# A change to a kernel

A Trainium2 kernel in raw Bass. Each change is traced through the code before it is run; then its result is given, and at the end why.

## The inputs

From the reference program:

~~~python
kernel_name = 'mk_macaron_d2_jaxref_r8_5182d2'
~~~

The reference program's inputs, by name, type and shape:

~~~text
L0_attn_hidden_states: float32 [2, 1024, 256]
L0_attn_Wq: float32 [256, 256]
L0_attn_Wk: float32 [256, 256]
L0_attn_Wv: float32 [256, 256]
L0_attn_Wo: float32 [256, 256]
L0_ffn_proj1: float32 [1024, 256]
L0_ffn_proj1_bias: float32 [1024]
L0_ffn_proj2: float32 [256, 1024]
L0_ffn_proj2_bias: float32 [256]
L0_ffn_gate_w: float32 [256, 8]
L1_attn_Wq: float32 [2048, 256]
L1_attn_Wk: float32 [512, 256]
L1_attn_Wv: float32 [512, 256]
L1_attn_Wo: float32 [256, 2048]
L1_attn_bo: float32 [256]
L1_ffn_W1: float32 [6, 1024, 256]
L1_ffn_B1: float32 [6, 1024]
L1_ffn_W2: float32 [6, 256, 1024]
L1_ffn_B2: float32 [6, 256]
L1_ffn_LN_G: float32 [5, 256]
L1_ffn_LN_B: float32 [5, 256]
~~~

## The kernel

This version passes the check below. Parts that the changes do not touch are left out, as marked.

~~~python
from contextlib import ExitStack
import concourse.bass as bass
import numpy as np
from concourse import mybir
from concourse.alu_op_type import AluOpType as ALU
PART = 128
BATCH, SEQ, DIM = 2, 1024, 256
TOKENS = BATCH * SEQ
HIDDEN = 1024
BLOCKS = 6
CHUNK = 512
CHUNKS = TOKENS // CHUNK
TILES = TOKENS // PART
TPC = CHUNK // PART
KD = DIM // PART
HT = HIDDEN // PART
EPS = 1e-5
HEADS = 16
HD0 = DIM // HEADS
HD1 = 128
KV1 = 4
GROUP = 4
GROUPS = BATCH * HEADS // GROUP
QT = SEQ // PART
# ... lines 25 to 35 left out
HROW = PART // 2
VW = HD0 + 1
V_W = 4 * KD * DIM
P_STEPS = 3
# ... lines 40 to 46 stand in the diff
PRE = (0, 1, 3)
def build(nc, a):
    f32, f32r, i32, bf16 = mybir.dt.float32, mybir.dt.float32r, mybir.dt.int32, mybir.dt.bfloat16
    ACT = mybir.ActivationFunctionType
    AX = mybir.AxisListType
    ctx = ExitStack()
    with ctx:
        def sb(name, shape, dt=f32, stack=ctx):
            return stack.enter_context(nc.sbuf_tensor(name, shape, dt))
        def sem(name):
            return ctx.enter_context(nc.semaphore(name))
        x = sb("x", [PART, TILES, DIM])
        xT = sb("xT", [PART, 2, KD, TOKENS], f32r)
# ... lines 60 to 63 left out
        rows = sb("rows", [PART, 1 + 2 * BLOCKS, DIM])
# ... lines 65 to 87 left out
        att = ExitStack()
# ... lines 89 to 92 left out
        v_sb = sb("v_sb", [PART, 2, QT, HD1], f32r, att)
        w_o1 = sb("w_o1", [PART, 2, GROUP * DIM], f32r, att)
        p_lo = sb("p_lo", [PART, P_AT(4)], f32, att)
        p_hi = sb("p_hi", [PART, P_AT(8) - P_AT(4)], f32, att)
        pT = sb("pT", [PART, 2, PT_SLOTS, CHUNK], f32r, att)
# ... lines 98 to 127 stand in the diff
        y_ps = ps[:, YPS:YPS + 2, :].rearrange("p b (t e) -> p (b t) e", e=DIM)
        in_loaded = sem("in_loaded")
        lnb_loaded = sem("lnb_loaded")
        tab_ready = sem("tab_ready")
# ... lines 132 to 139 left out
        mm2_done = sem("mm2_done")
# ... lines 141 to 146 left out
        aff_done = sem("aff_done")
        xTh_done = sem("xTh_done")
        xT_ready = sem("xT_ready")
# ... lines 150 to 154 left out
        att_tab = sem("att_tab")
        ident_ready = sem("ident_ready")
        a_loaded = sem("a_loaded")
        a_high = sem("a_high")
        a_low = sem("a_low")
        proj_ready = sem("proj_ready")
        rope_term = sem("rope_term")
        rope_taken = sem("rope_taken")
        rope_sum = sem("rope_sum")
        rope_high = sem("rope_high")
        rope_low = sem("rope_low")
        v_ready = sem("v_ready")
        v_taken = sem("v_taken")
        v_ones = sem("v_ones")
        k_ones = sem("k_ones")
# ... lines 170 to 194 left out
        rope_stored = [sem(f"rope_stored_{s}") for s in range(2)]
# ... lines 196 to 200 left out
        def phase(k):
            p = Phase()
            p.k, p.blocks, p.l1 = k, FFN_BLOCKS[k], FFN_BLOCKS[k] > 1
            p.g0, p.n0 = CHUNKS * sum(FFN_BLOCKS[:k]), sum(FFN_BLOCKS[:k])
            p.pre = k in PRE
            p.s0 = p.g0 + CHUNKS * sum(j in PRE for j in range(k + 1))
            p.entries = sum(j in PRE for j in range(k + 1))
            p.norms0 = p.s0 - (CHUNKS - 1) * p.entries
            if k == 3:
                p.s0, p.norms0 = p.s0 - EARLY, p.norms0 + 1
            p.tab = 1 if p.l1 else 0
            p.xb0 = CHUNKS * BLOCKS if k == 3 else 0
            p.last = "final" if k == 3 else "last"
            return p
# ... lines 215 to 237 left out
        def tail(p):
            return (p.g0 + CHUNKS * p.blocks - 1, p.s0 + CHUNKS * p.blocks - 1, CHUNKS - 1,
                    p.blocks - 1, (p.n0 + p.blocks - 1) % 2, p.last)
        def positive(v):
            return not isinstance(v, int) or v > 0
        def wait(e, semaphore, v):
            if positive(v):
                e.wait_ge(semaphore, v)
# ... lines 246 to 252 left out
        def pe_transpose_chunk(pe, s):
            pe.wait_ge(xn_ready, s + 1)
            wait(pe, aff_done, s)
            for k in range(KD):
                for t in range(TPC):
                    last = nc.tensor.transpose(ps[:, TPS + k, t * PART:(t + 1) * PART],
                                               xn[:, t, k * PART:(k + 1) * PART], ident[:])
            last.then_inc(tr_ready, 1)
        def pe_step(pe, p, at, prev):
# ... lines 262 to 268 left out
            def mm1(j):
                wait(pe, gelu_done, HT * g + j + 1 - 4)
                first = True
                for wp, xp in PARTS:
                    for k in range(KD):
# ... lines 274 to 278 left out
                        first = False
# ... lines 280 to 294 left out
        def pe_second(pe, at, j):
            g, s, c, blk, par, kind = at
            pe.wait_ge(low_done, HT * g + j + 1)
            for t in range(TPC):
                if j == 0 and t % 2 == 0:
                    wait(pe, y_free, 2 * g - 1 + t // 2)
                for n, (hp, wp) in enumerate(PARTS):
                    last = nc.tensor.matmul(
                        y_ps[:, t, :], hid[:, hp, j % 4, t * PART:(t + 1) * PART],
                        w[par][:, wp, 1, j * DIM:(j + 1) * DIM],
                        start=j == 0 and n == 0 and t % 2 == 0, stop=j == HT - 1 and n == 2,
                        skip_group_check=True)
                if j == HT - 1 and t == 1:
# ... lines 308 to 314 stand in the diff
            if p.last != "final":
                pe_transpose_chunk(pe, tail(p)[1])
        def act_affine(act, s, c, row):
            wait_apart(act, (tr_ready, s + 1),
                       (xT_ready, s))
            for k in range(KD):
                last = nc.scalar.activation(xTf[:, k, :], ps[:, TPS + k, :], ACT.Identity,
                                            bias=bT[:, bass.ds(row * KD + k, 1)],
                                            scale=gT[:, bass.ds(row * KD + k, 1)])
            last.then_inc(aff_done, 1)
            wait_apart(act, (aff_done, s + 1))
            nc.scalar.activation(xT[:, 0, :, bass.ds(c * CHUNK, CHUNK)], xTf[:], ACT.Copy)\
                .then_inc(xTh_done, 1)
        def act_step(act, p, at, prev):
            g, s, c, blk, par, kind = at
            def gelu(j):
                wait_apart(act, (hid_ready, HT * g + j + 1),
                           (low_done, HT * g + j + 1 - 4))
                nc.scalar.activation(gel[:, j % 4, :], ps[:, HPS + j % 4, :], ACT.Gelu,
                                     bias=b1[:, bass.ds((p.tab + blk) * HT + j, 1)]).then_inc(gelu_done, 1)
            def high(j):
                act.wait_ge(gelu_done, HT * g + j + 1)
                wait(act, mm2_done, HT * g + j + 1 - 4)
                nc.scalar.activation(hid[:, 0, j % 4, :], gel[:, j % 4, :], ACT.Copy).then_inc(round_done, 1)
            for j in range(HT + 1):
                if j < HT:
                    gelu(j)
                if j >= 1:
# ... lines 343 to 348 stand in the diff
                    act_affine(act, prev[1], prev[2], prev[3] + 1 if prev[5] == "inner" else 0)
        NORM_LINKS = 14
        def dve_take(dve, p, at):
            g, s, c, blk, par, kind = at
            tiles = bass.ds(c * TPC, TPC)
            if p.l1:
                dve.wait_ge(xb_ready, p.xb0 + CHUNKS * blk + c + 1)
            for bank in range(2):
                two = slice(2 * bank, 2 * bank + 2)
                if p.l1:
                    add = xb[:, bass.ds(c * TPC + 2 * bank, 2), :]
                else:
                    add = rows[:, B2_0:B2_0 + 1, :].broadcast_to([PART, 2, DIM])
                if bank == 0:
                    dve.wait_ge(y_half, g + 1)
                else:
                    dve.wait_ge(mm2_done, HT * g + HT)
                nc.vector.tensor_tensor(rb[:, two, :], y_ps[:, two, :], add, ALU.add).then_inc(y_free, 1)
            dve.wait_ge(y_free, 2 * g + 2)
            if kind != "inner":
                nc.vector.scalar_tensor_tensor(x[:, tiles, :], rb[:], 0.5, x[:, tiles, :], ALU.mult, ALU.add)\
                    .then_inc(x_updated, 1)
                wait_apart(dve, (x_updated, CHUNKS * p.k + c + 1))
        def dve_norm(dve, s, c, inner, xb_made, before, chunks=1, early=False):
# ... lines 373 to 381 left out
            tiles = TPC * chunks
# ... lines 383 to 417 left out
        def dve_low_input(dve, s, c):
            dve.wait_ge(xTh_done, s + 1)
            chunk = bass.ds(c * CHUNK, CHUNK)
            nc.vector.tensor_tensor(xT[:, 1, :, chunk], xTf[:], xT[:, 0, :, chunk].bitcast(f32),
                                    ALU.subtract).then_inc(xT_ready, 1)
        def dve_step(dve, p, at, prev):
            g, s, c, blk, par, kind = at
            def low(j):
                dve.wait_ge(round_done, HT * g + j + 1)
                nc.vector.tensor_tensor(hid[:, 1, j % 4, :], gel[:, j % 4, :],
                                        hid[:, 0, j % 4, :].bitcast(f32), ALU.subtract).then_inc(low_done, 1)
# ... lines 429 to 433 left out
            if prev is not None and prev[5] != "final":
                parts = dve_norm(dve, prev[1], prev[2], prev[5] == "inner", xb_before(p, prev),
                                 prev[1] - p.s0 + p.norms0)
            for j in range(HT):
                low(j)
                if late and (c == 0 or j == 0):
# ... lines 440 to 445 stand in the diff
                    dve_take(dve, p, prev)
                if 2 <= j < 6:
                    for part in parts[:2 if j >= 4 else 1]:
                        part()
# ... lines 450 to 460 left out
        def dve_entry(dve, p):
# ... lines 462 to 465 left out
            for part in parts[:-CHUNKS]:
                part()
            for c in range(CHUNKS + 1):
                if c < CHUNKS:
                    parts[c - CHUNKS]()
                if c > 0:
# ... lines 472 to 485 stand in the diff
        def pool_residual(pool, c):
            nc.gpsimd.tensor_tensor(xb[:, bass.ds(c * TPC, TPC), :], xn[:], rows[:, B2_1:B2_1 + 1, :]
                                    .broadcast_to([PART, TPC, DIM]), ALU.add).then_inc(xb_ready, 1)
        def pool_xb(pool, s, c, blk, scaled):
            wait_apart(pool, (xn_ready, s + 1))
            tiles = bass.ds(c * TPC, TPC)
            def row(r):
# ... lines 493 to 563 left out
        def in_order(engine, heads, first=0, last=GROUP, closing=None):
# ... lines 565 to 655 left out
        def a1_piece(part, which, h=0, k=0):
# ... lines 657 to 781 left out
        def dve_att(dve, i1):
# ... lines 783 to 791 left out
            def low(h, m):
                q0 = key_tile(m)[2]
# ... lines 794 to 813 left out
            def add_head(h, r):
# ... lines 815 to 818 left out
                for t in range(2):
                    dst = x[:, bass.ds(b * QT + 2 * r + t, 1), :].rearrange("p o e -> p (o e)")
# ... lines 821 to 824 left out
            def early(h, n):
# ... lines 826 to 828 left out
                nc.vector.tensor_tensor(xT[:, 1, k, cols], ps[:, MISC_PS, :], xT[:, 0, k, cols].bitcast(f32),
                                        ALU.subtract).then_inc(misc_free, 1)
# ... lines 831 to 837 left out
        def pool_split_a1(pool, i, first, pieces=range(10)):
            wait_apart(pool, (w1_loaded, 16 * (i + 1)))
            for piece in pieces:
                tile, at = (w_kvq, piece) if piece < 6 else (w_o1, piece - 6)
                cols = slice(at * DIM, (at + 1) * DIM)
                if not first:
                    wait_apart(pool, (misc_ready, A1_MISC * (i - 1) + last_use(piece)))
                nc.gpsimd.tensor_copy(tile[:, 0, cols], a1_raw[:, piece, :]).then_inc(w1_high, 1)
# ... lines 846 to 946 stand in the diff
                    sp.wait_ge(t_ready, T_GROUP * (g - 2))
                b, first = g // GROUP, g % GROUP * GROUP
                for a in range(2):
# ... lines 950 to 956 stand in the diff
                sp.wait_ge(ring_free, RING.index(("N", g)) + 1)
# ... lines 958 to 982 stand in the diff
                load_maxima(g)
                if 1 <= g < GROUPS - 2:
                    load_heads(g + 2)
        TILE_STEPS = [(qc, kt) for qc in range(2) for kt in range(4 * qc + 4)]
        ROW_STEPS = [(3, 0), (2, 0), (1, 0), (0, 0), (7, 1), (6, 1), (5, 1), (4, 1), (4, 0), (5, 0), (6, 0), (7, 0)]
        T_GROUP = 2 * len(TILE_STEPS)
        AHEAD, AV_LAG = 8, 1
        RING_PS = (4, 5, 7)
        AV0_PS = 6
        def plan_a0():
            todo, last_t = [], T_GROUP * GROUPS
            def rows_of(j):
                g, (u, p) = j // T_GROUP, divmod(j % T_GROUP, 2)
                todo.append(("U", g, u, p))
                if j % T_GROUP == T_GROUP - 1:
# ... lines 998 to 1004 stand in the diff
                j = T_GROUP + AHEAD + 2 * i + half
                if j < last_t:
                    rows_of(j)
                elif j == last_t + 1:
                    todo.append(("N", GROUPS - 1))
            for i in range(steps + AV_LAG):
# ... lines 1011 to 1013 left out
                if i >= AV_LAG:
                    g, s = divmod(i - AV_LAG, len(TILE_STEPS))
                    todo.append(("A", g, s))
                    qc, kt = TILE_STEPS[s]
# ... lines 1018 to 1034 left out
        def run_a0(todo):
            for word in PLAN:
                if word[0] in todo:
                    todo[word[0]](*word[1:])
        def tile_step(s):
            qc, kt = TILE_STEPS[s]
            q0 = max(0, kt - 4 * qc) * PART
            return qc, kt, q0, CHUNK - q0, kt >= 4 * qc
        def row_step(u):
            qt, kc = ROW_STEPS[u]
# ... lines 1045 to 1048 left out
        def pe_attend_a0(pe):
            def ring(item):
                n, bank = ring_bank(item)
                wait(pe, ring_free, n - 2)
                return bank
            def causal(a, dst, turned, part):
                rows64 = slice(a * HROW, (a + 1) * HROW)
# ... lines 1056 to 1071 stand in the diff
                        last[a] = causal(a, dst[a][:, width - PART:width], 0, part)
                for a in range(2):
                    last[a].then_inc(ring_ready, 1)
# ... lines 1075 to 1088 stand in the diff
                        last = causal(a, dst[a], 1, part)
                last.then_inc(t_ready, 1)
            def weighted(g, s):
# ... lines 1092 to 1097 stand in the diff
                    mine = slice(32 * h, 32 * h + 32)
# ... lines 1099 to 1105 stand in the diff
                dst = ring(("N", g))
                pe.wait_ge(max_joined, g + 1)
                nc.tensor.transpose(dst[:, 0:PART], nmx[:, g % 2, :], ident[:]).then_inc(ring_ready, 1)
            def turn_context(g, qc):
                dst = ring(("C", g, qc))
# ... lines 1111 to 1115 left out
            def turn_back(b, k, half):
                dst = ring(("E", b, k, half))
                pe.wait_ge(ring_free, RING.index(("C", GROUP * b + GROUP - 1, 1)) + 1)
# ... lines 1119 to 1122 left out
            def output(b, r):
                dst = ring(("O", b, r))
                pe.wait_ge(ring_free, RING.index(("E", b, 1, 1)) + 1)
                pe.wait_ge(a_low, 4)
                first = True
                for t in range(2):
                    tok = slice((2 * r + t) * PART, (2 * r + t + 1) * PART)
                    for cp, wp in PARTS:
                        for k in range(KD):
                            last = nc.tensor.matmul(dst[:, t * DIM:(t + 1) * DIM], ctxT0[:, cp, k, tok],
                                                    w_o[:, wp, k * DIM:(k + 1) * DIM], start=first,
# ... lines 1134 to 1147 stand in the diff
                if g:
                    act.wait_ge(ring_ready, RING.index(("C", g - 1, qc)) + 1)
                nc.scalar.activation(ctx_raw[:, qc, :], ps[:, AV0_PS, :], ACT.Copy).then_inc(ctx_taken, 1)
            def high_maxima(g):
# ... lines 1152 to 1155 left out
                nc.scalar.activation(nmT[:, g % 2, 0, :], src[0:GROUP * QT, 0:PART], ACT.Copy).then_inc(ring_high, 1)
            def high_context(b, k, half):
                n, src = ring_bank(("E", b, k, half))
                act.wait_ge(ring_ready, n + 1)
                if b:
# ... lines 1161 to 1170 stand in the diff
                    dve.wait_ge(ring_ready, n + 1)
                    nc.vector.tensor_reduce(nmx[:, g % 2, at:at + 1], src[:, 0:width], AX.X, ALU.max, negate=True)\
                        .then_inc(ring_free, 1)
            def join_maxima(g):
                dve.wait_ge(ring_free, RING.index(("U", g, len(ROW_STEPS) - 1, 1, 1)) + 1)
# ... lines 1176 to 1178 left out
            def low_maxima(g):
                _, src = ring_bank(("N", g))
                dve.wait_ge(ring_high, BY_BOTH.index(("N", g)) + 1)
                nc.vector.tensor_tensor(nmT[:, g % 2, 1, :], src[0:GROUP * QT, 0:PART],
                                        nmT[:, g % 2, 0, :].bitcast(f32), ALU.subtract).then_inc(ring_free, 1)
            def normalise(g, qc):
# ... lines 1185 to 1187 left out
                if (g, qc) != (0, 0):
                    dve.wait_ge(ring_free, RING.index(("C", g - 1 + qc, 1 - qc)) + 1)
# ... lines 1190 to 1198 left out
            def low_context(b, k, half):
                _, src = ring_bank(("E", b, k, half))
                cols = slice(half * CHUNK, (half + 1) * CHUNK)
                dve.wait_ge(ring_high, BY_BOTH.index(("E", b, k, half)) + 1)
                nc.vector.tensor_tensor(ctxT0[:, 1, k, cols], src, ctxT0[:, 0, k, cols].bitcast(f32), ALU.subtract)\
                    .then_inc(ring_free, 1)
            def output(b, r):
                n, src = ring_bank(("O", b, r))
                dst = x[:, b * QT + 2 * r:b * QT + 2 * r + 2, :]
# ... lines 1208 to 1215 stand in the diff
        ATT_BEFORE = {1: 0, 3: 1}
        def x_ready(e, k):
            if k == 0:
                e.wait_ge(in_loaded, 16 * N_IN)
# ... lines 1220 to 1232 left out
        def _(sp):
            for t in range(CHUNKS):
                tiles = slice(t * TPC, (t + 1) * TPC)
                sp.dma_start(x[:, tiles, :], a["x"].rearrange("(t p) e -> p t e", p=PART)[:, tiles, :])\
                    .then_inc(in_loaded, 16)
            sp.dma_start(ident[:], a["ident"]).then_inc(in_loaded, 16)
            sp.dma_start(b1[:], a["b1"]).then_inc(in_loaded, 16)
            sp.dma_start(gT[:, KD:], a["gT"]).then_inc(in_loaded, 16)
            sp.dma_start(bT[:, KD:], a["bT"]).then_inc(in_loaded, 16)
            sp.dma_start(rows[:], a["rows"].partition_broadcast(PART)).then_inc(in_loaded, 16)
            sp.dma_start(lnb[:], a["lnb"].partition_broadcast(PART)).then_inc(lnb_loaded, 16)
# ... lines 1244 to 1250 left out
            for k in range(PHASES):
# ... lines 1252 to 1267 left out
                if k == 3:
                    sp.wait_ge(w1_split, 10 * GROUPS)
# ... lines 1270 to 1275 left out
            for c in range(CHUNKS):
                sp.wait_ge(x_updated, CHUNKS * (PHASES - 1) + c + 1)
                sp.dma_start(a["out"].rearrange("(t p) e -> p t e", p=PART)[:, c * TPC:(c + 1) * TPC, :],
                             x[:, c * TPC:(c + 1) * TPC, :]).then_inc(out_stored, 16)
            sp.wait_ge(out_stored, 16 * CHUNKS)
        @block.gpsimd
        def _(pool):
# ... lines 1283 to 1288 left out
            nc.gpsimd.tensor_copy(steps_b[:], steps_raw).then_inc(ident_ready, 1)
            nc.gpsimd.tensor_tensor(rows[:, B2_1 + 1:B2_1 + BLOCKS, :], rows[:, B2_1 + 1:B2_1 + BLOCKS, :],
                                    lnb[:], ALU.add).then_inc(rows_ready, 1)
            pool.wait_ge(rows_ready, 1)
# ... lines 1293 to 1299 stand in the diff
                    pool.wait_ge(mm2_done, HT * p.g0)
                    pool_split_a1(pool, 0, True, range(6, 10))
                    for c in range(CHUNKS):
                        pool.wait_ge(xn_ready, S_ATT[1] - CHUNKS + 1 + c)
                        tiles = slice(c * TPC, (c + 1) * TPC)
                        nc.gpsimd.tensor_tensor(x[:, tiles, :], x[:, tiles, :], rows[:, BO:BO + 1, :]
                                                .broadcast_to([PART, TPC, DIM]), ALU.add).then_inc(bo_added, 1)
# ... lines 1307 to 1320 left out
        @block.scalar
        def _(act):
            act.wait_ge(in_loaded, 16 * N_IN)
            act.wait_ge(tab_ready, 1)
# ... lines 1325 to 1331 stand in the diff
                    act.wait_ge(av_done, 12 * GROUP * GROUPS)
                    entry_high(act, p, (2, 3))
                if p.pre and k != 3:
                    x_ready(act, k)
# ... lines 1336 to 1344 stand in the diff
            dve.wait_ge(ident_ready, 3)
# ... lines 1346 to 1352 stand in the diff
                if p.pre:
                    x_ready(dve, k)
                dve_entry(dve, p)
                walk(p, dve, lambda at, prev: dve_step(dve, p, at, prev))
                dve_tail(dve, p)
        @block.tensor
        def _(pe):
            pe.wait_ge(in_loaded, 16 * N_IN)
            for k in range(PHASES):
# ... lines 1362 to 1368 stand in the diff
                pre_posts(pe, k, lambda p, s, c: pe_transpose_chunk(pe, s))
                walk(p, pe, lambda at, prev: pe_step(pe, p, at, prev))
                pe_tail(pe, p)
def rotation():
# ... lines 1373 to 1379 left out
def layout(d):
# ... lines 1381 to 1387 left out
    def heads(w, swap=False):
# ... lines 1389 to 1393 left out
    row, col, half = np.arange(PART)[:, None] % HROW, np.arange(PART)[None], PART // 2
# ... lines 1395 to 1400 left out
    for n in range(KV1):
        rows = slice(n * HD1, (n + 1) * HD1)
# ... lines 1403 to 1429 left out
~~~

## The check

Each version is built for the chip and then run in the instruction-level simulator with its race detector on. The run must end, and the outputs must be finite and agree with the reference within bounds. A version can fail by a data race, a semaphore race, a deadlock, NaN or inf, wrong values, a read of memory that it has not written, or a refusal by the build. The simulator fills memory that was never written with NaN and refuses most reads of bytes that still belong to an earlier tile.

## Change 1, to the kernel above

~~~diff
--- before.py
+++ after.py
@@ -40,7 +40,6 @@
 STACK = 3 * HD0
 LAG = 3
 V_ROWS = TILES * (HEADS * VW + HD0) + 6 * PART + TPC * GROUP
-SECOND_ROT = 6 * KD * HIDDEN - (V_ROWS + QT * DIM + 2 * CHUNK)
 def P_AT(qt):
     return PART * qt * (qt + 1) // 2
 PARTS = ((1, 0), (0, 1), (0, 0))
@@ -98,30 +97,34 @@
         ctxT = sb("ctxT", [PART, 2, SEQ], f32r, att)
         att.close()
         att = ExitStack()
-        qk_own = sb("qk_own", [PART, 2, 2, SEQ], f32r, att)
+        rot_in = ExitStack()
+        rot = sb("rot", [PART, 4, SEQ], f32, rot_in)
+        rot_in.close()
+        pT0_last = sb("pT0_last", [PART, GROUP, CHUNK], f32, att)
+        ctx_n = sb("ctx_n", [PART, QT, DIM], f32, att)
         v_f = sb("v_f", [PART, TILES, HEADS * VW + HD0], f32, att)
         nmx = sb("nmx", [PART, 2, PART], f32, att)
         nmT = sb("nmT", [GROUP * QT, 2, 2, PART], f32r, att)
         rec = sb("rec", [PART, TPC, GROUP], f32, att)
+        sb("to_second_w", [PART, 4 * KD * HIDDEN - V_ROWS], f32, att)
         w_in = ExitStack()
         w_qkv = sb("w_qkv", [PART, 2, V_W + KD * DIM], f32r, w_in)
-        w_o = sb("w_o", [PART, 2, KD * DIM], f32r, w_in)
         w_in.close()
-        ctx_n = sb("ctx_n", [PART, QT, DIM], f32, att)
+        ctxT0 = sb("ctxT0", [PART, 2, KD, SEQ], f32r, att)
         ctx_raw = sb("ctx_raw", [PART, 2, CHUNK], f32, att)
-        sb("past_w_o", [PART, SECOND_ROT], f32, att)
-        rot_in = ExitStack()
-        rot = sb("rot", [PART, 4, SEQ], f32, rot_in)
-        rot_in.close()
-        ctxT0 = sb("ctxT0", [PART, 2, KD, SEQ], f32r, att)
+        w_o = sb("w_o", [PART, 2, KD * DIM], f32r, att)
+        q_own = sb("q_own", [PART, 2, SEQ], f32r, att)
         turn = ExitStack()
         rope = sb("rope", [PART, 3, 2, CHUNK], f32, turn)
         rope_hl = sb("rope_hl", [PART, 2, 2, CHUNK], f32r, turn)
         turn.close()
-        pT0 = sb("pT0", [PART, P_STEPS, GROUP, CHUNK], f32, att)
+        pT0_first = sb("pT0_first", [PART, P_STEPS - 1, GROUP, CHUNK], f32, att)
+        sb("past_rope", [PART, 2, CHUNK], f32, att)
+        k_own = sb("k_own", [PART, 2, SEQ], f32r, att)
         att.close()
-        QK = [qk_own[:, :, :, :]] \
-            + [xT[:, part, :, :].rearrange("p k (c n) -> p k c n", c=2) for part in range(2)]
+        PT0 = [pT0_first[:, n, :, :] for n in range(P_STEPS - 1)] + [pT0_last[:, :, :]]
+        QK = [(q_own[:, :, :], k_own[:, :, :])] \
+            + [tuple(xT[:, part, :, b * SEQ:(b + 1) * SEQ] for part in range(2)) for b in range(BATCH)]
         qk_dram = nc.dram_tensor("qk_dram", (2, DIM, 2, TOKENS), f32, kind="Internal").ap()
         ps = ctx.enter_context(nc.psum_tensor("ps", [PART, 8, CHUNK], f32))
         HPS, YPS, TPS = 0, 4, 6
@@ -308,7 +311,7 @@
                     last.then_inc(y_half, 1)
             last.then_inc(mm2_done, 1)
         def pe_tail(pe, p):
-            if p.k == 2:
+            if p.k in (0, 2):
                 return
             for j in range(HT - LAG, HT):
                 pe_second(pe, tail(p), j)
@@ -343,6 +346,8 @@
                     high(j - 1)
                 if j == 3 and splits_next(p, kind):
                     act_split(act, p, at)
+                if p.k == 0 and prev is None and 4 <= j < 8:
+                    act_split_a0(act, j - 4)
                 if first_block(p, at) and (c, j) in ((0, HT), (1, 5)):
                     act_affine(act, p.s0 - EARLY + c, EARLY + c, 0)
                 if j == HT and prev is not None and prev[5] != "final":
@@ -440,6 +445,10 @@
                     late.pop(0)()
                 if opening and (c, j) == (1, 5):
                     dve_low_input(dve, p.s0 - 1, EARLY + 1)
+                if p.k == 0 and prev is None and 5 <= j < 8:
+                    dve_split_a0(dve, j - 5)
+                    if j == 7:
+                        dve_split_a0(dve, 3)
                 if j == 4 and splits_next(p, kind):
                     dve_split(dve, p, at)
                 if j == 1 and prev is not None:
@@ -472,14 +481,12 @@
                     dve_low_input(dve, s + c - 1, c - 1)
         def dve_tail(dve, p):
             g, s, c, blk, par, kind = tail(p)
-            if p.k == 2:
+            if p.k in (0, 2):
                 return
             dve_take(dve, p, tail(p))
             if p.last != "final":
                 for part in dve_norm(dve, s, c, False, xb_before(p, tail(p)), s - p.s0 + p.norms0):
                     part()
-                if p.k == 0:
-                    dve_split_a0(dve)
                 dve_low_input(dve, s, c)
         xb_flat = xb[:, :, :].rearrange("p t e -> p (t e)")
         xb_raw = xb_flat.rearrange("p (h n) -> p h n", h=2)
@@ -846,101 +853,58 @@
                 pool.wait_ge(w1_high, 10 * i + piece + 1)
                 nc.gpsimd.tensor_tensor(tile[:, 1, cols], a1_raw[:, piece, :], tile[:, 0, cols].bitcast(f32),
                                         ALU.subtract).then_inc(w1_split, 1)
-        PIECES = [(qk, half) for qk in range(2) for half in range(KD)]
-        N_PIECES = BATCH * CHUNKS // 2 * len(PIECES)
+        PIECES = [(chunk, qk, half) for chunks, halves in (((0, 1), (0,)), ((0, 1), (1,)), ((2, 3), (0, 1)))
+                  for chunk in chunks for half in halves for qk in range(2)]
+        N_PIECES = len(PIECES)
+        V_FROM, U_FROM, U_EACH = 4, 6, 3
         def a0_split(piece):
             if piece == 3:
                 return w_o, slice(0, KD * DIM), slice(V_W + KD * DIM, A0_W)
             cols = (slice(V_W, V_W + KD * DIM), slice(0, 2 * KD * DIM), slice(2 * KD * DIM, V_W))[piece]
             return w_qkv, cols, cols
-        def rope_pieces(e, body):
+        def rope_piece(n):
+            chunk, qk, half = PIECES[n]
+            return chunk * CHUNK, chunk * CHUNK % SEQ, qk, half, n % 2
+        def value_pair(n):
+            return n - V_FROM if 0 <= n - V_FROM < TILES // 2 else None
+        def act_split_a0(act, piece):
+            act.wait_ge(a_loaded, 16)
+            tile, to, of = a0_split(piece)
+            nc.scalar.activation(tile[:, 0, to], xb_flat[:, of], ACT.Copy).then_inc(a_high, 1)
+        def dve_split_a0(dve, piece):
+            tile, to, of = a0_split(piece)
+            dve.wait_ge(a_high, piece + 1)
+            nc.vector.tensor_tensor(tile[:, 1, to], xb_flat[:, of], tile[:, 0, to].bitcast(f32), ALU.subtract)\
+                .then_inc(a_low, 1)
+        def pool_rope_a0(pool):
+            def low_part(n):
+                pool.wait_ge(rope_high, n + 1)
+                nc.gpsimd.tensor_tensor(rope_hl[:, 1, n % 2, :], rope[:, 2, n % 2, :],
+                                        rope_hl[:, 0, n % 2, :].bitcast(f32), ALU.subtract).then_inc(rope_low, 1)
+            def ones(buffer):
+                nc.gpsimd.memset(buffer[1].bitcast(f32), 1.0).then_inc(k_ones, 1)
+            pool.wait_ge(mm2_done, HT * CHUNKS)
             for n in range(N_PIECES):
-                chunk, (qk, half) = n // len(PIECES), PIECES[n % len(PIECES)]
-                body(n, chunk * CHUNK, chunk * CHUNK % SEQ, qk, half, n % 2)
-        def pe_project_a0(pe):
-            pe.wait_ge(xT_ready, S_ATT[0])
-            def piece(n, token, seq, qk, half, slot):
+                pool.wait_ge(rope_taken, n + 1)
                 if n >= 2:
-                    pe.wait_ge(rope_taken, n - 1)
-                for swap in range(2):
-                    pe.wait_ge(a_low, qk + 2)
-                    first = True
-                    for wp, xp in PARTS:
-                        for k in range(KD):
-                            at = ((2 * qk + swap) * KD + k) * DIM + half * PART
-                            last = nc.tensor.matmul(ps[:, 2 * slot + swap, :], w_qkv[:, wp, at:at + PART],
-                                                    xT[:, xp, k, bass.ds(token, CHUNK)], start=first,
-                                                    stop=(wp, xp) == (0, 0) and k == KD - 1)
-                            first = False
-                last.then_inc(proj_ready, 1)
-                values(n)
-            def values(t):
-                wait(pe, v_taken, t - 3)
-                first = True
-                for wp, xp in PARTS:
-                    for k in range(KD):
-                        last = nc.tensor.matmul(ps[:, 4 + t % 4, 0:DIM],
-                                                xT[:, xp, k, t * PART:(t + 1) * PART],
-                                                w_qkv[:, wp, V_W + k * DIM:V_W + (k + 1) * DIM], start=first,
-                                                stop=(wp, xp) == (0, 0) and k == KD - 1)
-                        first = False
-                last.then_inc(v_ready, 1)
-            rope_pieces(pe, piece)
-            pe.wait_ge(v_taken, TILES)
-            pe.wait_ge(rope_taken, N_PIECES)
-        def act_split_a0(act):
-            act.wait_ge(a_loaded, 16)
-            act.wait_ge(mm2_done, HT * CHUNKS)
-            for piece in range(4):
-                tile, to, of = a0_split(piece)
-                nc.scalar.activation(tile[:, 0, to], xb_flat[:, of], ACT.Copy).then_inc(a_high, 1)
-        def dve_split_a0(dve):
-            for piece in range(4):
-                tile, to, of = a0_split(piece)
-                dve.wait_ge(a_high, piece + 1)
-                nc.vector.tensor_tensor(tile[:, 1, to], xb_flat[:, of], tile[:, 0, to].bitcast(f32), ALU.subtract)\
-                    .then_inc(a_low, 1)
-        def act_project_a0(act):
-            def piece(n, token, seq, qk, half, slot):
-                act.wait_ge(v_ready, n + 1)
-                nc.scalar.activation(v_f[:, n, 0:HEADS * VW].rearrange("p (h d) -> p h d", h=HEADS)[:, :, 0:HD0],
-                                     ps[:, 4 + n % 4, 0:DIM].rearrange("p (h d) -> p h d", h=HEADS),
-                                     ACT.Copy).then_inc(v_taken, 1)
-                act.wait_ge(rope_sum, n + 1)
-                if n >= 2:
-                    act.wait_ge(rope_stored[slot], 16 * (n // 2))
-                nc.scalar.activation(rope_hl[:, 0, slot, :], rope[:, 2, slot, :], ACT.Copy)\
-                    .then_inc(rope_high, 1)
-            act.wait_ge(v_ones, 1)
-            rope_pieces(act, piece)
-        def dve_project_a0(dve):
-            def low_part(n):
-                dve.wait_ge(rope_high, n + 1)
-                nc.vector.tensor_tensor(rope_hl[:, 1, n % 2, :], rope[:, 2, n % 2, :],
-                                        rope_hl[:, 0, n % 2, :].bitcast(f32), ALU.subtract).then_inc(rope_low, 1)
-            def piece(n, token, seq, qk, half, slot):
-                dve.wait_ge(proj_ready, n + 1)
-                for term in range(2):
-                    nc.vector.tensor_tensor(rope[:, term, slot, :], ps[:, 2 * slot + term, :],
-                                            rot[:, 2 * qk + term, seq:seq + CHUNK], ALU.mult)\
-                        .then_inc(rope_taken if term else rope_term, 1)
+                    pool.wait_ge(rope_low, n - 1)
+                nc.gpsimd.tensor_tensor(rope[:, 2, n % 2, :], rope[:, 0, n % 2, :], rope[:, 1, n % 2, :],
+                                        ALU.add).then_inc(rope_sum, 1)
                 if n:
                     low_part(n - 1)
-                dve.wait_ge(rope_taken, n + 1)
-                nc.vector.tensor_tensor(rope[:, 2, slot, :], rope[:, 0, slot, :], rope[:, 1, slot, :],
-                                        ALU.add).then_inc(rope_sum, 1)
-            dve.wait_ge(att_tab, 16)
-            rope_pieces(dve, piece)
+                if n == 1:
+                    ones(QK[0])
+                    nc.gpsimd.memset(v_f[:], 1.0).then_inc(v_ones, 1)
+                if n == 2:
+                    nc.gpsimd.memset(nmx[:], 0.0).then_inc(v_ones, 1)
+                if n == 9:
+                    pool.wait_ge(proj_ready, 8)
+                    pool.wait_ge(v_ready, QT // 2)
+                    ones(QK[1])
             low_part(N_PIECES - 1)
-        def pool_ones_a0(pool):
-            pool.wait_ge(mm2_done, HT * CHUNKS)
-            nc.gpsimd.memset(v_f[:], 1.0).then_inc(v_ones, 1)
-            nc.gpsimd.memset(nmx[:], 0.0).then_inc(v_ones, 1)
-            for n, buffer in enumerate(QK):
-                if n == 1:
-                    pool.wait_ge(proj_ready, N_PIECES)
-                    pool.wait_ge(v_ready, TILES)
-                nc.gpsimd.memset(buffer[:, 1, :, :].bitcast(f32), 1.0).then_inc(k_ones, 1)
+            pool.wait_ge(proj_ready, N_PIECES)
+            pool.wait_ge(v_ready, TILES // 2)
+            ones(QK[2])
         def sp_project_a0(sp, load):
             def load_heads(g):
                 if g >= 3:
@@ -950,7 +914,7 @@
                     for qk, parts in enumerate(((0, 0, 1), (0, 1, 0))):
                         for r, part in enumerate(parts):
                             row = a * HROW + r * HD0
-                            sp.dma_start(QK[g % 3][row:row + HD0, qk, :, :].bitcast(f32),
+                            sp.dma_start(QK[g % 3][qk][row:row + HD0, :, :].bitcast(f32),
                                          qk_dram[qk, first * HD0:(first + GROUP) * HD0, part, b * SEQ:(b + 1) * SEQ]
                                          .rearrange("(p a d) n -> a d p n", p=2, a=2)[a]).then_inc(qk_loaded[g % 3], 16)
             def load_maxima(g):
@@ -958,25 +922,27 @@
                 for h in range(GROUP):
                     for part in range(2):
                         row = h % 2 * HROW + STACK + part
-                        sp.dma_start(QK[g % 3][row:row + 1, 0, h // 2, :].rearrange("o (t n) -> o t n", n=PART)
+                        sp.dma_start(QK[g % 3][0][row:row + 1, h // 2, :].rearrange("o (t n) -> o t n", n=PART)
                                      .bitcast(f32),
                                      nmT[h * QT:(h + 1) * QT, g % 2, part, :].bitcast(f32))\
                             .then_inc(mx_loaded[g % 3], 16)
-            def piece(n, token, seq, qk, half, slot):
+            for n in range(N_PIECES):
+                token, seq, qk, half, slot = rope_piece(n)
                 sp.wait_ge(rope_low, n + 1)
                 sp.dma_start(qk_dram[qk, half * PART:(half + 1) * PART, :, bass.ds(token, CHUNK)],
                              rope_hl[:, :, slot, :].bitcast(f32)).then_inc(rope_stored[slot], 16)
-                if n == N_PIECES // 2:
+                if n == 4:
                     for stored in rope_stored:
-                        sp.wait_ge(stored, 16 * N_PIECES // 4)
+                        sp.wait_ge(stored, 32)
                     sp.wait_ge(k_ones, 1)
                     load_heads(0)
-            rope_pieces(sp, piece)
+                if n == 9:
+                    sp.wait_ge(k_ones, 2)
+                    load_heads(1)
             sp.wait_ge(a_low, 4)
             load(1, 0, xb_raw)
             sp.wait_ge(k_ones, 3)
-            for g in (1, 2):
-                load_heads(g)
+            load_heads(2)
             for stored in rope_stored:
                 sp.wait_ge(stored, 16 * N_PIECES // 2)
             for g in range(GROUPS):
@@ -998,7 +964,17 @@
                     todo.append(("J", g))
                 if g and j % T_GROUP == 1:
                     todo.append(("N", g - 1))
-            for j in range(T_GROUP + AHEAD):
+            todo.append(("S",))
+            norm = {0: (0,), 1: (1,), 2: (2, 3), 3: (4, 5)}
+            for n in range(N_PIECES):
+                todo.append(("P", n))
+                todo += [("L", k) for k in norm.get(n, ())]
+                if n == V_FROM - 1:
+                    todo.append(("G",))
+                if n >= U_FROM:
+                    for j in range((n - U_FROM) * U_EACH, min((n - U_FROM + 1) * U_EACH, T_GROUP + AHEAD)):
+                        rows_of(j)
+            for j in range((N_PIECES - U_FROM) * U_EACH, T_GROUP + AHEAD):
                 rows_of(j)
             late, steps = {}, last_t // 2
             def rows_beside(i, half):
@@ -1056,16 +1032,53 @@
                 at = (2 * turned + part) * PART
                 return nc.tensor.matmul(dst[:, part * HROW:(part + 1) * HROW], steps_b[rows64, at:at + PART],
                                         steps_b[rows64, 4 * PART:4 * PART + HROW], start=False, stop=part == 1)
+            def second_tail():
+                for j in range(HT - 3, HT):
+                    pe_second(pe, tail(phase(0)), j)
+            def piece(n):
+                token, seq, qk, half, slot = rope_piece(n)
+                pe.wait_ge(a_low, qk + 2)
+                pe.wait_ge(xT_ready, S_ATT[0] - (2 if n < 8 else 0))
+                if n >= 2:
+                    pe.wait_ge(rope_taken, n - 1)
+                for swap in range(2):
+                    first = True
+                    for wp, xp in PARTS:
+                        for k in range(KD):
+                            at = ((2 * qk + swap) * KD + k) * DIM + half * PART
+                            last = nc.tensor.matmul(ps[:, 2 * slot + swap, :], w_qkv[:, wp, at:at + PART],
+                                                    xT[:, xp, k, bass.ds(token, CHUNK)], start=first,
+                                                    stop=(wp, xp) == (0, 0) and k == KD - 1)
+                            first = False
+                last.then_inc(proj_ready, 1)
+                if value_pair(n) is not None:
+                    values(value_pair(n))
+            def values(m):
+                if m == 0:
+                    pe.wait_ge(aff_done, S_ATT[0])
+                wait(pe, v_taken, m)
+                first = True
+                for t in range(2):
+                    for wp, xp in PARTS:
+                        for k in range(KD):
+                            tok = slice((2 * m + t) * PART, (2 * m + t + 1) * PART)
+                            last = nc.tensor.matmul(ps[:, AV0_PS, t * DIM:(t + 1) * DIM], xT[:, xp, k, tok],
+                                                    w_qkv[:, wp, V_W + k * DIM:V_W + (k + 1) * DIM], start=first,
+                                                    stop=(wp, xp) == (0, 0) and k == KD - 1, skip_group_check=True)
+                            first = False
+                last.then_inc(v_ready, 1)
             def rows(g, u, p):
                 qt, kc, width, diagonal = row_step(u)
+                if (g, u, p) == (0, 0, 0):
+                    pe.wait_ge(aff_done, S_ATT[0])
                 if (u, p) == (0, 0):
                     pe.wait_ge(qk_loaded[g % 3], 192 * (g // 3 + 1))
                 dst = [ring(("U", g, u, p, a)) for a in range(2)]
                 last = [None, None]
                 for a in range(2):
                     stack = slice(a * HROW, a * HROW + STACK)
-                    last[a] = nc.tensor.matmul(dst[a][:, 0:width], QK[g % 3][stack, 0, p, qt * PART:(qt + 1) * PART],
-                                               QK[g % 3][stack, 1, p, kc * CHUNK:kc * CHUNK + width],
+                    last[a] = nc.tensor.matmul(dst[a][:, 0:width], QK[g % 3][0][stack, p, qt * PART:(qt + 1) * PART],
+                                               QK[g % 3][1][stack, p, kc * CHUNK:kc * CHUNK + width],
                                                start=True, stop=not diagonal)
                 for part in range(2 if diagonal else 0):
                     for a in range(2):
@@ -1075,14 +1088,16 @@
             def tiles(g, s, p):
                 qc, kt, q0, width, diagonal = tile_step(s)
                 i = T_GROUP * g + 2 * s + p
+                if (g, s, p) == (0, 0, 0):
+                    pe.wait_ge(rope_taken, N_PIECES)
                 if (s, p) == (0, 0):
                     pe.wait_ge(mx_loaded[g % 3], 128 * (g // 3 + 1))
                 wait(pe, t_exp, i - 1)
                 dst = [ps[:, 2 * p + a, 0:width] for a in range(2)]
                 for a in range(2):
                     stack = slice(a * HROW, a * HROW + STACK + 2)
-                    last = nc.tensor.matmul(dst[a], QK[g % 3][stack, 1, p, kt * PART:(kt + 1) * PART],
-                                            QK[g % 3][stack, 0, p, qc * CHUNK + q0:(qc + 1) * CHUNK],
+                    last = nc.tensor.matmul(dst[a], QK[g % 3][1][stack, p, kt * PART:(kt + 1) * PART],
+                                            QK[g % 3][0][stack, p, qc * CHUNK + q0:(qc + 1) * CHUNK],
                                             start=True, stop=not diagonal)
                 for part in range(2 if diagonal else 0):
                     for a in range(2):
@@ -1092,6 +1107,8 @@
                 qc, kt, q0, width, _ = tile_step(s)
                 step = len(TILE_STEPS) * g + s
                 pe.wait_ge(t_exp, 2 * step + 2)
+                if (g, s) == (0, 0):
+                    pe.wait_ge(v_taken, TILES // 2)
                 if kt == 0:
                     wait(pe, ctx_taken, 2 * g + qc)
                 for h in range(GROUP):
@@ -1099,7 +1116,7 @@
                     at = (g % GROUP * GROUP + h) * VW
                     last = nc.tensor.matmul(ps[mine, AV0_PS, q0:q0 + width],
                                             v_f[:, g // GROUP * QT + kt, at:at + 32],
-                                            pT0[:, step % P_STEPS, h, 0:width], start=kt == 0,
+                                            PT0[step % P_STEPS][:, h, 0:width], start=kt == 0,
                                             stop=kt == 4 * qc + 3, skip_group_check=True)
                 last.then_inc(av0_done, 1)
             def turn_maxima(g):
@@ -1134,14 +1151,15 @@
                                                     stop=(cp, wp) == (0, 0) and k == KD - 1, skip_group_check=True)
                             first = False
                 last.then_inc(ring_ready, 1)
-            run_a0(dict(U=rows, T=tiles, A=weighted, N=turn_maxima, C=turn_context, E=turn_back, O=output))
+            run_a0(dict(S=second_tail, P=piece, G=lambda: pe_transpose_chunk(pe, tail(phase(0))[1]),
+                        U=rows, T=tiles, A=weighted, N=turn_maxima, C=turn_context, E=turn_back, O=output))
         def act_attend_a0(act):
             def tiles(g, s, p):
                 width = tile_step(s)[3]
                 step = len(TILE_STEPS) * g + s
                 act.wait_ge(t_ready, 2 * step + p + 1)
                 wait(act, av0_done, step - P_STEPS + 1)
-                nc.scalar.activation(pT0[:, step % P_STEPS, 2 * p:2 * p + 2, 0:width],
+                nc.scalar.activation(PT0[step % P_STEPS][:, 2 * p:2 * p + 2, 0:width],
                                      ps[:, 2 * p:2 * p + 2, 0:width], ACT.Exp).then_inc(t_exp, 1)
             def take_context(g, qc):
                 act.wait_ge(av0_done, len(TILE_STEPS) * g + 8 * qc + 4)
@@ -1161,10 +1179,29 @@
                     act.wait_ge(ring_ready, RING.index(("O", b - 1, 3)) + 1)
                 nc.scalar.activation(ctxT0[:, 0, k, half * CHUNK:(half + 1) * CHUNK], src, ACT.Copy)\
                     .then_inc(ring_high, 1)
-            run_a0(dict(T=tiles, X=take_context, N=high_maxima, E=high_context))
+            def piece(n):
+                slot = n % 2
+                m = value_pair(n)
+                if m is not None:
+                    if m == 0:
+                        act.wait_ge(v_ones, 1)
+                    act.wait_ge(v_ready, m + 1)
+                    nc.scalar.activation(
+                        v_f[:, 2 * m:2 * m + 2, 0:HEADS * VW].rearrange("p t (h d) -> p t h d", h=HEADS)[:, :, :, 0:HD0],
+                        ps[:, AV0_PS, :].rearrange("p (t h d) -> p t h d", t=2, h=HEADS), ACT.Copy)\
+                        .then_inc(v_taken, 1)
+                act.wait_ge(rope_sum, n + 1)
+                if n >= 2:
+                    act.wait_ge(rope_stored[slot], 16 * (n // 2))
+                nc.scalar.activation(rope_hl[:, 0, slot, :], rope[:, 2, slot, :], ACT.Copy)\
+                    .then_inc(rope_high, 1)
+            run_a0(dict(P=piece, G=lambda: act_affine(act, tail(phase(0))[1], CHUNKS - 1, 0),
+                        T=tiles, X=take_context, N=high_maxima, E=high_context))
         def dve_attend_a0(dve):
             def rows(g, u, p):
                 qt, kc, width, _ = row_step(u)
+                if (g, u, p) == (0, 0, 0):
+                    dve.wait_ge(v_ones, 2)
                 for a in range(2):
                     n, src = ring_bank(("U", g, u, p, a))
                     at = (GROUP * kc + 2 * p + a) * QT + qt
@@ -1208,8 +1245,20 @@
                 dve.wait_ge(ring_ready, n + 1)
                 nc.vector.tensor_tensor(dst, src.rearrange("p (t e) -> p t e", t=2), dst, ALU.add)\
                     .then_inc(ring_free, 1)
-            dve.wait_ge(v_ones, 2)
-            run_a0(dict(U=rows, J=join_maxima, N=low_maxima, C=normalise, E=low_context, O=output))
+            p, at = phase(0), tail(phase(0))
+            norm = dve_norm(dve, at[1], at[2], False, 0, at[1] - p.s0 + p.norms0)
+            def piece(n):
+                token, seq, qk, half, slot = rope_piece(n)
+                dve.wait_ge(proj_ready, n + 1)
+                if n >= 2:
+                    dve.wait_ge(rope_sum, n - 1)
+                for term in range(2):
+                    nc.vector.tensor_tensor(rope[:, term, slot, :], ps[:, 2 * slot + term, :],
+                                            rot[:, 2 * qk + term, seq:seq + CHUNK], ALU.mult)\
+                        .then_inc(rope_taken if term else rope_term, 1)
+            dve.wait_ge(att_tab, 16)
+            run_a0(dict(S=lambda: dve_take(dve, p, at), P=piece, L=lambda k: norm[k](),
+                        G=lambda: dve_low_input(dve, at[1], at[2]), U=rows, J=join_maxima, N=low_maxima, C=normalise, E=low_context, O=output))
         steps_raw = rb[:, 1:TPC, :].rearrange("p t e -> p (t e)")[:, 0:STEPS]
         ATT_END = {0: (ring_free, len(RING)), 1: (misc_free, A1_MISC * GROUPS + 2 * EARLY)}
         S_ATT = {0: CHUNKS * 2, 1: CHUNKS * (2 + 1 + 1 + BLOCKS)}
@@ -1293,7 +1342,7 @@
             for k in range(PHASES):
                 p = phase(k)
                 if k == 1:
-                    pool_ones_a0(pool)
+                    pool_rope_a0(pool)
                 if k == 3:
                     pool.wait_ge(mm2_done, HT * (p.g0 - CHUNKS))
                     pool_split_a1(pool, 0, True, range(6))
@@ -1325,7 +1374,6 @@
             for k in range(PHASES):
                 p = phase(k)
                 if k == 1:
-                    act_project_a0(act)
                     act_attend_a0(act)
                 if k == 3:
                     attention(act, "act", act_att)
@@ -1336,9 +1384,7 @@
                     entry_high(act, p)
                 pre_posts(act, k, lambda p, s, c: act_affine(act, s, c, 0))
                 walk(p, act, lambda at, prev: act_step(act, p, at, prev))
-                if k == 0:
-                    act_split_a0(act)
-                if p.last != "final" and k != 2:
+                if k == 1:
                     act_affine(act, tail(p)[1], CHUNKS - 1, 0)
         @block.vector
         def _(dve):
@@ -1346,7 +1392,6 @@
             for k in range(PHASES):
                 p = phase(k)
                 if k == 1:
-                    dve_project_a0(dve)
                     dve_attend_a0(dve)
                 if k == 3:
                     attention(dve, "dve", dve_att)
@@ -1362,7 +1407,6 @@
                 p = phase(k)
                 if k == 1:
                     pe.wait_ge(ident_ready, 3)
-                    pe_project_a0(pe)
                     pe_attend_a0(pe)
                 if k == 3:
                     attention(pe, "pe", pe_att)
~~~

### Trace

1. Hunks in order.
- `SECOND_ROT` is dropped.
- The second `att` stack is laid out afresh, with `q_own`, `k_own`, `PT0` and `QK` as pairs split by batch.
- `pe_tail` and `dve_tail` return for phase 0.
- `act_step` and `dve_step` do the weight splits in the first step of phase 0 (`a_loaded`, `a_high`, `a_low`).
- `PIECES` is reordered; the rope sum and low part go to GpSimd.
- The SP loop changes its indexing and loads heads at n = 4 and n = 9.
- The plan gains S, P, L, G and early U words.
- PE gains `second_tail`, `piece`, `values` (bank 6) and three waits; ACT and DVE gain `piece` and G.
- The old projection calls are removed; the ACT tail affine runs for k == 1 only.

2. Layout in words per partition. V_ROWS = 4608 + 768 + 16 = 5392.
- `rot` 0–4096, later `pT0_last` 0–2048 and `ctx_n` 2048–4096.
- `v_f` from 4096, padded to 12288.
- `w_qkv` 12288–17408, later `ctxT0` and `ctx_raw`.
- `w_o` 17408–18432, `q_own` 18432–20480.
- `rope` 20480–23552, `rope_hl` 23552–25600, later `pT0_first` 20480–24576.
- `k_own` 25600–27648.

The old stack ended at 26624, so growth is 4 KiB; the total cannot be formed. The feed-forward tiles under these bytes and the load of `rot` are in lines left out.

3. The splits lose `act.wait_ge(mm2_done, HT * CHUNKS)`. Do they overwrite live weights? `w_qkv` formerly began at 9488 and now begins 8192 words (one `w` tile) past `v_f`, after `to_second_w`; phase 0 runs with par = 0. The position of `w` is left out. ACT splits pieces 0–3 at j = 4–7; DVE takes 0, 1, 2, 3 at j = 5, 6, 7, 7, each behind `a_high`. `low(7)` needs `high(7)` at ACT j = 8, which needs no split from DVE, so no cycle forms. PE's `a_low >= qk + 2` also covers piece 0, the value weights.

4. The tail of phase 0. `second_tail` runs j = 5, 6, 7, matching LAG = 3, and brings `mm2_done` to 32. L runs parts 0–5; `dve_step` consumes 1 + 1 + 2 + 2 = 6 parts, the same count. `dve_norm` is called before `dve_take`, as in `dve_step`, and the parts execute only after S. With s0 = 4 the tail has s = 7, so G raises `tr_ready`, `aff_done` and `xT_ready` to 8 = S_ATT[0]. The old condition for the ACT affine selected k = 0, 1; G supplies k = 0.

5. Inputs of the pieces. n = 0–3 are chunks 0, 1 half 0; n = 4–7 the same chunks half 1; n = 8–15 chunks 2, 3. For n < 8 the wait is `xT_ready >= 6`, which is s = 5, chunk 1. Value pairs m = 0–3 (n = 4–7) read tiles 0–7, inside chunks 0, 1. Pairs m = 4–7 (n = 8–11) follow the wait for 8. Both are covered.

6. PSUM.
- Banks 0–3: PE's S waits `low_done >= 32`, after the last gelu read. Slot reuse waits `rope_taken >= n - 1`. The first T waits `rope_taken >= 16`.
- Bank 6: `values(0)` waits `aff_done >= 8`; pair m waits `v_taken >= m`; `weighted(0, 0)` waits `v_taken >= 8`.
- Within a pair only the first matmul has `start`. The Trainium skill (PSUM — Partial Sum Buffer) states that this clears the bits over the whole bank, so t = 1 overwrites its disjoint columns first and then accumulates.
- Banks 4, 5, 7: the first U waits `aff_done >= 8`, which follows `dve_take` through `xn_ready`.

No two engines meet in a bank.

7. The rope chain per slot. DVE's write of `rope[:, 0:2]` at n waits `rope_sum >= n - 1`, the sum n − 2. The GpSimd sum waits `rope_taken >= n + 1` and `rope_low >= n - 1`; the latter follows `rope_high` for n − 2, so both readers of `rope[:, 2]` are done. The Trainium skill (PSUM — Partial Sum Buffer) calls the VectorE queue strict FIFO, and term 1 carries `rope_taken`, the arrangement PE already relied on. `low_part(n)` waits `rope_high >= n + 1`, behind ACT's `rope_stored[slot] >= 16 * (n // 2)`, so the earlier store has left the slot. All GpSimd operands are SBUF, and an f32r output from GpSimd appears in `pool_split_a1`. DVE's first `rope` write follows `dve_take`'s wait for `mm2_done >= 32`.

8. Head loads. Groups 0 and 1 need rows 0–128 of batch 0, pieces 0–3. At n = 4 SP waits 32 on both semaphores with store 4 in flight on slot 0. Can store 4 fill the count? ACT had seen `rope_stored[0] >= 32` before `rope_high` 5, hence before store 4 was issued; slot 1 has only stores 1 and 3. The wait is unambiguous. Group 2 needs pieces 4–7: ACT saw 64 on each slot at n = 8, 9, and SP has passed `rope_low >= 16`.

9. `QK[1]` is `xT` tokens 0–1024. Its last readers are piece 7 and pair 3; the memset waits `proj_ready >= 8` and `v_ready >= 4`, and the loads wait `k_ones >= 2`. `QK[2]` waits 16 and 8, then `k_ones >= 3`. Rows 48, 49 and 112, 113 hold ones in k and the maxima in q, written before T through `mx_loaded`; U reads 48 rows only. The memsets of `k_own` and `v_f` follow `mm2_done >= 32`; ACT waits `v_ones >= 1`, DVE's first U `v_ones >= 2`.

10. Aliases. `pT0_first` over `rope` and `rope_hl`: Exp follows `t_ready`, then `mx_loaded`, issued after SP waited 128 on both `rope_stored`. `pT0_last` and `ctx_n` over `rot` come after `rope_taken >= 16`. `ctx_raw` and `ctxT0` over `w_qkv` come after `av0_done`, later than every projection in PE order.

11. Cycles. PE's G needs L5, which follows DVE P3, fed by PE P3. ACT P3 needs store 1, hence `low_part(1)` at GpSimd n = 2. U j = 0 after P6 needs the load at SP n = 4: `rope_low` 5 comes at GpSimd n = 5, needing only P5. U j = 24 (g = 1) falls after P14 and needs SP n = 9: `rope_low` 10 at GpSimd n = 10. J(0) lands after P13, N(0) after P14; j = 30, 31 follow the loop, giving all 32 rows. Every wait points to an earlier plan word.

12. Weighing. The printed lines show no certain fault. The open points lie in unseen lines: what shares words 0–4096 with `rot`, when `a_loaded` is raised, and the 4 KiB of growth. The riskiest visible access is the overwrite of `xT` batch 0 while projections continue, closed by `pool.wait_ge(proj_ready, 8)` and `pool.wait_ge(v_ready, QT // 2)`. The version is expected to pass.

Verdict before the run: it passes the check (chance of passing: 64 in 100).

### Result

The version passed the check. It also gave the right result on a Trainium2 chip.

## Why change 1 passed

A near version failed with a data race:

~~~text
PsumBankConflict: PSUM bank conflict (core 0): Activation READ(ps) and the earlier PE WRITE(ps) both use PSUM bank 6, partitions 0-31, and nothing orders them: the earlier instruction is PE instruction #712 and engine Activation is only synchronized with PE instructions through #706.
Prior Instruction I-11699 :  PE Matmult out=[dt.float32@ps_set+3328:[[4096, 128], [1, 256]]] in=[dt.float32r@w_qkv_set+2304:[[5120, 128], [1, 256]], dt.float32r@xT_set+2176:[[8192, 128], [1, 128]]] start_tensor_calc=False stop_tensor_calc=True tile_size=(128, 128) tile_position=(0, 0)  update:S[v_ready]++1
[cut]
~~~

From that version to this one (the hunks that bear on the fault; 2 others are left out):

~~~diff
--- before.py
+++ after.py
@@ -866,8 +866,6 @@
             chunk, qk, half = PIECES[n]
             return chunk * CHUNK, chunk * CHUNK % SEQ, qk, half, n % 2
-        def value_tiles(n):
-            return [t for t in (2 * (n - V_FROM), 2 * (n - V_FROM) + 1) if 0 <= t < TILES]
-        def value_half(t):
-            return ps[:, AV0_PS, t % 2 * DIM:(t % 2 + 1) * DIM]
+        def value_pair(n):
+            return n - V_FROM if 0 <= n - V_FROM < TILES // 2 else None
         def act_split_a0(act, piece):
             act.wait_ge(a_loaded, 16)
@@ -1054,18 +1052,19 @@
                             first = False
                 last.then_inc(proj_ready, 1)
-                for t in value_tiles(n):
-                    values(t)
-            def values(t):
-                if t == 0:
+                if value_pair(n) is not None:
+                    values(value_pair(n))
+            def values(m):
+                if m == 0:
                     pe.wait_ge(aff_done, S_ATT[0])
-                wait(pe, v_taken, t - 1)
+                wait(pe, v_taken, m)
                 first = True
-                for wp, xp in PARTS:
-                    for k in range(KD):
-                        last = nc.tensor.matmul(value_half(t), xT[:, xp, k, t * PART:(t + 1) * PART],
-                                                w_qkv[:, wp, V_W + k * DIM:V_W + (k + 1) * DIM],
-                                                start=first and t % 2 == 0,
-                                                stop=(wp, xp) == (0, 0) and k == KD - 1, skip_group_check=True)
-                        first = False
+                for t in range(2):
+                    for wp, xp in PARTS:
+                        for k in range(KD):
+                            tok = slice((2 * m + t) * PART, (2 * m + t + 1) * PART)
+                            last = nc.tensor.matmul(ps[:, AV0_PS, t * DIM:(t + 1) * DIM], xT[:, xp, k, tok],
+                                                    w_qkv[:, wp, V_W + k * DIM:V_W + (k + 1) * DIM], start=first,
+                                                    stop=(wp, xp) == (0, 0) and k == KD - 1, skip_group_check=True)
+                            first = False
                 last.then_inc(v_ready, 1)
             def rows(g, u, p):
@@ -1183,11 +1182,13 @@
             def piece(n):
                 slot = n % 2
-                for t in value_tiles(n):
-                    if t == 0:
+                m = value_pair(n)
+                if m is not None:
+                    if m == 0:
                         act.wait_ge(v_ones, 1)
-                    act.wait_ge(v_ready, t + 1)
+                    act.wait_ge(v_ready, m + 1)
                     nc.scalar.activation(
-                        v_f[:, t, 0:HEADS * VW].rearrange("p (h d) -> p h d", h=HEADS)[:, :, 0:HD0],
-                        value_half(t).rearrange("p (h d) -> p h d", h=HEADS), ACT.Copy).then_inc(v_taken, 1)
+                        v_f[:, 2 * m:2 * m + 2, 0:HEADS * VW].rearrange("p t (h d) -> p t h d", h=HEADS)[:, :, :, 0:HD0],
+                        ps[:, AV0_PS, :].rearrange("p (t h d) -> p t h d", t=2, h=HEADS), ACT.Copy)\
+                        .then_inc(v_taken, 1)
                 act.wait_ge(rope_sum, n + 1)
                 if n >= 2:
~~~

The tightest place is PSUM bank 6 (`AV0_PS`), which now holds two value tiles at once. The Trainium skill (PSUM — Partial Sum Buffer) states the deciding rule: two engines on one bank and quadrant collide even on disjoint columns, so the guard goes by bank.

The near version treated the halves as two buffers, `value_half(t)` behind `wait(pe, v_taken, t - 1)`. For t = 1 the value is 0 and no wait is issued. ScalarE's copy of tile t waited only `v_ready >= t + 1`, while TensorE went straight on to tile t + 1 in the other half.

The message fits: I-11699 writes 256 columns at `ps_set+3328` = 6 × 512 + 256, the upper half, from `xT_set+2176` = 2048 + 128, tile 1 at k = 1. #712 lies six matmuls past #706, one tile's group, so the reader is likely the copy of tile 0.

Here all twelve matmuls of a pair precede a single `last.then_inc(v_ready, 1)`. ScalarE reads the whole bank after `act.wait_ge(v_ready, m + 1)`, and `wait(pe, v_taken, m)` holds pair m until pair m − 1 is copied. `pe.wait_ge(v_taken, TILES // 2)` hands the bank to `weighted`.

The trace in hindsight. Step 6 decided it: "pair m waits `v_taken >= m`" is the wait that the near version set one tile too loose (`t - 1`). The reported pair, tiles 0 and 1, is ordered here by the single `v_ready` increment after both tiles, which step 6 did not name. Step 12 ranked the overwrite of `xT` as riskiest, whereas the near run broke at bank 6.

Several steps rested on left-out lines: step 2 on the SBUF total and the tiles that lie under the new layout, step 3 on the position of `w`, step 4 on `FFN_BLOCKS` and the part count of `dve_norm`, and step 5 on the mapping of s = 5 to chunk 1. The passing run settles the doubts about space, the bytes shared with `rot`, and `a_loaded`.

To carry over. When two matmul results are packed into halves of one PSUM bank, check that the reader's wait covers every matmul into that bank and that the next write waits for the reader of either half; disjoint columns do not make a double buffer.
